# A change to a kernel

A Trainium2 kernel in raw Bass. Each change is traced through the code before it is run; then its result is given, and at the end why.

## The inputs

From the reference program:

~~~python
kernel_name = 'mk_adaln_d2_jaxref_r8_0e26ff'
~~~

The reference program's inputs, by name, type and shape:

~~~text
L0_attn_x: float32 [4, 1024, 128]
L0_attn_W_in: float32 [128, 512]
L0_attn_b_in: float32 [512]
L0_attn_conv_w: float32 [256, 1, 4]
L0_attn_conv_b: float32 [256]
L0_attn_A: float32 [256, 16]
L0_attn_C: float32 [256, 16]
L0_attn_Dp: float32 [256]
L0_attn_W_out: float32 [256, 128]
L0_attn_b_out: float32 [128]
L0_ffn_w_ln1: float32 [128]
L0_ffn_Wq: float32 [128, 1024]
L0_ffn_Wkva: float32 [128, 48]
L0_ffn_Wkvb: float32 [16, 512]
L0_ffn_Wo: float32 [1024, 128]
L0_ffn_w_ln2: float32 [128]
L0_ffn_Wgate: float32 [128, 8]
L0_ffn_expert_bias: float32 [8]
L0_ffn_Wg: float32 [8, 128, 64]
L0_ffn_Wu: float32 [8, 128, 64]
L0_ffn_Wd: float32 [8, 64, 128]
L0_ffn_sWg: float32 [1, 128, 64]
L0_ffn_sWu: float32 [1, 128, 64]
L0_ffn_sWd: float32 [1, 64, 128]
L0_c: float32 [4, 128]
L0_wmod: float32 [128, 768]
L1_attn_Wd_q_w: float32 [128, 64]
L1_attn_Wd_q_b: float32 [64]
L1_attn_Wu_q_w: float32 [64, 128]
L1_attn_Wu_q_b: float32 [128]
L1_attn_Wq_r_w: float32 [64, 128]
L1_attn_Wq_r_b: float32 [128]
L1_attn_Wk_r_w: float32 [128, 128]
L1_attn_Wk_r_b: float32 [128]
L1_attn_Wd_kv_w: float32 [128, 64]
L1_attn_Wd_kv_b: float32 [64]
L1_attn_Wu_k_w: float32 [64, 128]
L1_attn_Wu_k_b: float32 [128]
L1_attn_Wu_v_w: float32 [64, 128]
L1_attn_Wu_v_b: float32 [128]
L1_attn_Wo_w: float32 [128, 128]
L1_attn_Wo_b: float32 [128]
L1_ffn_Wr: float32 [128, 8]
L1_ffn_W1: float32 [8, 128, 512]
L1_ffn_b1: float32 [8, 512]
L1_ffn_W2: float32 [8, 512, 128]
L1_ffn_b2: float32 [8, 128]
L1_ffn_fw1: float32 [128, 512]
L1_ffn_fb1: float32 [512]
L1_ffn_fw2: float32 [512, 128]
L1_ffn_fb2: float32 [128]
L1_c: float32 [4, 128]
L1_wmod: float32 [128, 768]
~~~

## The kernel

This version passes the check below. Parts that the changes do not touch are left out, as marked.

~~~python
import numpy as np
from contextlib import ExitStack, contextmanager
import concourse.bass as bass
from concourse import mybir
F32 = mybir.dt.float32
BF16 = mybir.dt.bfloat16
ALU = mybir.AluOpType
ACT = mybir.ActivationFunctionType
AX = mybir.AxisListType
B, T, D = 4, 1024, 128
N = B * T
E = 256
NS = 16
H = 16
HG = 4
NG = H // HG
CH = 512
# ... lines 18 to 40 left out
def semaphore(nc, ctx, name):
    ctx.sems.append(nc.alloc_semaphore(name))
    return ctx.sems[-1]
def begin(nc, S, A):
    with stage(nc) as ctx:
        def sb(name, shape):
            return ctx.enter_context(nc.sbuf_tensor("b_" + name, shape, F32))
        def sem(name):
            return semaphore(nc, ctx, "b_" + name)
        cT, cs, wm = sb("cT", [D, 2, B]), sb("cs", [D, 2, B]), sb("wm", [D, 2, 6 * D])
        sign, mag = sb("sign", [D, B]), sb("mag", [D, B])
        xc, sq, rows = sb("xc", [D, N]), sb("sq", [D, N]), sb("rows", [D, 128])
# ... lines 53 to 60 left out
        def mod_cols(l):
            lo = (1 - l) * T
# ... lines 63 to 153 left out
def mean_rows(pe, S, ps, sq, b):
    for k in range(4):
        for c in range(2):
            h, q = 4 * (b // 2) + k, 2 * (b % 2) + c
            at = b * T + c * CH + k * 128
            last = pe.matmul(ps[32 * q:32 * q + 32, 0:128], S.mean_sel[:, h, :], sq[:, at:at + 128], start=(h == 0), stop=(h == 2 * B - 1))
    return last
def spread_rows(pe, S, ps, rows, pair):
    for k in range(4):
        for q in range(4):
            h, at = 4 * pair + k, pair * 2 * T + q * CH + k * 128
            last = pe.matmul(ps[:, at:at + 128], S.spread[32 * q:32 * q + 32, h, :], rows[32 * q:32 * q + 32, :], start=True, stop=True)
    return last
def layernorm(nc, S, l, kind, issue=None, absorb=False):
# ... lines 168 to 171 left out
        rows = ctx.enter_context(nc.sbuf_tensor(f"rows{l}{kind}", [D, 128], F32))
# ... lines 173 to 231 left out
def rmsnorm(nc, S, src, dst, weight, name, issue=None):
    with stage(nc) as ctx:
        sq = ctx.enter_context(nc.sbuf_tensor(f"sq_{name}", [D, N], F32))
        rows = ctx.enter_context(nc.sbuf_tensor(f"rows_{name}", [D, 128], F32))
        ps = ctx.enter_context(nc.psum_tensor(f"ps_{name}", [D, N], F32))
        squared, squared_dve, meansq, root, inverted, spread = [semaphore(nc, ctx, f"{name}_{x}") for x in
# ... lines 238 to 270 left out
def recurrent(nc, S, A):
    PAD = 3
    with ExitStack() as outer:
# ... lines 274 to 283 left out
        with stage(nc) as ctx:
            ROUNDS, TOLERANCE, STEPS, LOADS = 6, 1e-5, 64, 2 + 2 * 4 + 1
# ... lines 286 to 292 left out
            ps_last = ctx.enter_context(nc.psum_tensor("ps_last", [128, CH], F32))
            ps_y = [ps[1 + e // 2][:, (e % 2) * CH:(e % 2 + 1) * CH] for e in range(4)]
            ps_o = [ps[0][:, 0:CH], ps[0][:, CH:T], u[:, :], ps_last[:, :]]
            GROUP = [[(b, c) for c in range(2) for b in (odd, odd + 2)] for odd in range(2)]
            ORDER = (1, 0, 2, 3)
            loaded, padded, projected, evacuated, tapped, convolved, driven, stepped = [
                semaphore(nc, ctx, "ssm_" + x) for x in
                ("loaded", "padded", "projected", "evacuated", "tapped", "convolved", "driven", "stepped")]
            started, added, tanh_done, squared, residual, sloped, scanned, crossed, corrected = [
                semaphore(nc, ctx, "newton_" + x) for x in
# ... lines 303 to 305 left out
            read, skipped, gated_first, gated, out_ready, joined = [
                semaphore(nc, ctx, f"ssm_{x}") for x in ("read", "skipped", "gated_first", "gated", "out", "joined")]
            block = ctx.enter_context(nc.Block())
            @block.sync
            def _(sp):
# ... lines 311 to 313 left out
                for j in range(4):
                    for odd in range(2):
                        lo = 32 * j + NS * odd
# ... lines 317 to 523 left out
    def sb(name, shape):
        return ctx.enter_context(nc.sbuf_tensor("l_" + name, shape, F32))
# ... lines 526 to 532 left out
    W.count = 12
# ... lines 534 to 547 left out
def latent_scores(nc, S, A, xn):
    R, M, KT, NGR = 16, 17, T // 128, B * NG
    NQ, NOB, NB, PR, NFIRST = 3, 4, 3, 6, 6
    STEPS = [(c, kt, max(c * CH, kt * 128), (c + 1) * CH - max(c * CH, kt * 128)) for c in range(2) for kt in range(4 * c + 4)]
    NI = len(STEPS)
    FIRST = sum(s[0] == 0 for s in STEPS)
    DIAGONAL = [i for i, (c, kt, q0, _) in enumerate(STEPS) if q0 == kt * 128]
    ND = len(DIAGONAL)
    NORM_AT = FIRST
# ... lines 557 to 569 left out
    def beside_units(n):
# ... lines 571 to 573 left out
        at = {i: [] for i in range(0, NI, 2)}
# ... lines 575 to 588 left out
    units = [("q", 0, p, 0) for p in range(2)] + max_units(0, (0,))
# ... lines 590 to 593 left out
    TURN_FROM, SCORES_FROM = FIRST_HALF + 2, FIRST_HALF + 5
# ... lines 595 to 599 left out
    units = units[:SCORES_FROM]
# ... lines 601 to 603 left out
        for k, (key, _) in enumerate(places):
# ... lines 605 to 634 left out
    tiles = 0
# ... lines 636 to 655 left out
    with stage(nc) as ctx:
        def sb(name, shape, dt=F32):
            return ctx.enter_context(nc.sbuf_tensor("l_" + name, shape, dt))
        def sem(name):
            return semaphore(nc, ctx, "l_" + name)
        W = S.latent
        Wq, Wk, Wl, Wvo, cos, sin, one_row, mask = W.Wq, W.Wk, W.Wl, W.Wvo, W.cos, W.sin, W.one_row, W.mask
        Q = [sb(f"Q{i}", [128, 2, 2, CH]) for i in range(NQ)]
        Qh = [sb(f"Qh{i}", [128, 2, T], BF16) for i in range(2)]
        Ql = [sb(f"Ql{i}", [128, 2, T], BF16) for i in range(2)]
        K = [sb(f"K{i}", [128, T]) for i in range(2)]
        Kh = [sb(f"Kh{i}", [128, T], BF16) for i in range(2)]
        Kl = [sb(f"Kl{i}", [128, T], BF16) for i in range(2)]
        V = [sb(f"V{i}", [128, KT, M]) for i in range(B)]
        P = [sb(f"P{i}", [128, 2, CH]) for i in range(PR - 2)] + [W.early[:, k * 2 * CH:(k + 1) * 2 * CH].rearrange("p (a c) -> p a c", a=2) for k in range(2)]
# ... lines 671 to 677 left out
        m_half, m_neg = sb("m_half", [128, 2, 2, 2, KT]), [sb(f"m_neg{c}", [128, 2, 2, KT // 2]) for c in range(2)]
# ... lines 679 to 681 left out
        ps_o = ctx.enter_context(nc.psum_tensor("l_ps_o", [128, CH], F32))
        rows = sb("rows", [128, 128])
# ... lines 684 to 689 left out
        st_ready, consumed, selected, pv_done = sem("st_ready"), sem("consumed"), sem("selected"), sem("pv_done")
        m_ready, m_landed = sem("m_ready"), [sem("m_landed0"), sem("m_landed1")]
        m_turned = sem("m_turned")
        o_kept, sums_stored, flat_loaded, inverted = sem("o_kept"), sem("sums_stored"), sem("flat_loaded"), sem("inverted")
# ... lines 694 to 706 left out
        def _(sp):
# ... lines 708 to 720 left out
            def spread_sums(n):
# ... lines 722 to 731 left out
                at = 64 * (n % 2)
# ... lines 733 to 743 left out
        def _(pe):
            def tile(k):
                return ps_t[:, k % NB, :]
            def emit(u):
# ... lines 748 to 752 left out
                if kind == "max":
                    _, n, qt, p, lo, w = unit
# ... lines 755 to 796 left out
            def scores(n, i, p):
                c, kt, q0, w = STEPS[i]
# ... lines 799 to 809 left out
            def values(n, i):
                c, kt, q0, w = STEPS[i]
                pe.wait_ge(consumed, slot["s", n, i, 1] + 1)
                if i in DIAGONAL:
                    pe.wait_ge(selected, 2 * (n * ND + DIAGONAL.index(i) + 1))
                if kt == 0 and (n or i):
                    pe.wait_ge(o_kept, 2 * n + c)
                if i == 0 and n % NG == 0:
                    pe.wait_ge(tile_freed, v_tile[n // NG] + 1)
                final = i + 1 == NI or STEPS[i + 1][0] != c
                for j in range(HG):
                    last = pe.matmul(ps_o[32 * j:32 * j + M, q0 - c * CH:CH], V[n // NG][:, kt, :],
                                     P[(2 * (n * NI + i) + j // 2) % PR][:, j % 2, 0:w], start=(kt == 0), stop=final)
                last.then_inc(pv_done, 1)
# ... lines 824 to 840 left out
            def square_sums(b):
# ... lines 842 to 845 left out
                for k in range(4):
                    for c in range(2):
                        h, q, at = 4 * (b // 2) + k, 2 * (b % 2) + c, c * CH + k * 128
# ... lines 849 to 885 left out
            at = SCORES_FROM
# ... lines 887 to 963 left out
        def _(pool):
# ... lines 965 to 978 left out
            def part(u):
                if units[u][0] not in ("q", "k"):
                    return
                whole, high, low = place(u)
                pool.wait_ge(halved, turn_of[units[u]] + 1)
                pool.tensor_tensor(low, whole, high, ALU.subtract).then_inc(split, 1)
            def norm(w, c):
                cols, hi = slice(c * CH, (c + 1) * CH), 128 if w < 2 * B - 1 else 64
# ... lines 987 to 1009 left out
        def _(dve):
# ... lines 1011 to 1024 left out
            def take(u):
# ... lines 1026 to 1028 left out
                if kind == "max":
                    _, n, qt, p, lo, w = unit
# ... lines 1031 to 1041 left out
                if kind == "v":
                    dve.tensor_copy(V[x][:, :, 1:M], ps[:, 0:KT * R].rearrange("q (k r) -> q k r", r=R)).then_inc(tile_freed, 1)
# ... lines 1044 to 1057 left out
            def settle(h):
                tiles = slice(h % 2 * KT // 2, (h % 2 + 1) * KT // 2)
                dve.wait_ge(tile_freed, reduced_by[h])
                if h >= 2:
                    dve.wait_ge(m_turned, h - 1)
                dve.tensor_tensor(m_neg[h % 2][:, :, :, :], m_half[:, 0, :, :, tiles], m_half[:, 1, :, :, tiles], ALU.min).then_inc(m_ready, 1)
            def invert(n):
                dve.wait_ge(flat_loaded, 16 * (n + 1))
                dve.reciprocal(flat[n % 2][:, :], flat[n % 2][:, :]).then_inc(inverted, 1)
            def part_first(r):
                u = [u for u in range(len(units)) if turn_of.get(units[u]) == r][0]
                whole, high, low = place(u)
                dve.wait_ge(halved, r + 1)
                dve.tensor_tensor(low, whole, high, ALU.subtract).then_inc(split_first, 1)
            def divide_last(c):
                n, cols = NGR - 1, slice(c * CH, (c + 1) * CH)
# ... lines 1074 to 1083 left out
            ends = {t: x for x, t in reduced_by.items()}
            for u in range(len(units)):
                for n in range(1, NGR - 1):
                    if u == (3 * phase_from[n] + phase_from[n + 1]) // 4:
                        invert(n - 1)
# ... lines 1089 to 1094 left out
                if units[u][0] == "max" and tile_of[u] + 2 in ends:
                    settle(ends[tile_of[u] + 2])
            invert(NGR - 2)
# ... lines 1098 to 1101 left out
def head_weights(nc, ctx, S, A):
    def sb(name, shape):
        return ctx.enter_context(nc.sbuf_tensor("h_" + name, shape, F32))
# ... lines 1105 to 1109 left out
    W.count = 14
# ... lines 1111 to 1116 left out
    sp.dma_start(W.Wo[:, :, :], A["WoG1"].rearrange("p (g d) -> p g d", g=2)).then_inc(W.loaded, 16)
def head_attention(nc, S, A):
    M, KT, NGR, MP = 9, T // 128, B * NG, 3
    QP, KP = (0, 0, 0, 1, 1, 2), (0, 1, 2, 0, 1, 0)
# ... lines 1121 to 1127 stand in the diff
    for b in range(1, B):
        for k, (x, c) in enumerate(PROJECT):
            AT[(b - 1) * NG + k // 4, (1, 3, 9, 11)[k % 4]] = (x, b, c)
            SKIP.add(((b - 1) * NG + k // 4, (5, 7, 13, 15)[k % 4]))
    for b in range(B - 1):
        SKIP |= {((b + 1) * NG + g, i) for g in (2, 3) for i in (5,)}
# ... lines 1134 to 1140 stand in the diff
            if i in TURNS and 2 * n + 1 + TURNS.index(i) < 2 * NGR:
                order.append(("turn", 2 * n + 1 + TURNS.index(i)))
            order += [("s", n, i, p) for p in range(2)]
            if (n, i) in AT:
                order.append(AT[n, i])
    item = {x: k for k, x in enumerate(order)}
    sums1 = nc.dram_tensor("sums1", [NGR, 128, T], F32).ap()
    inv1 = nc.dram_tensor("inverse_sums1", [NGR, HG, T], F32).ap()
    with stage(nc) as ctx:
        def sb(name, shape, dt=F32):
            return ctx.enter_context(nc.sbuf_tensor("h_" + name, shape, dt))
        def sem(name):
            return semaphore(nc, ctx, "h_" + name)
        W = S.head
        Wd, bd, Wk, Wo, bv = W.Wd, W.bd, W.Wk, W.Wo, W.bv
        G = S.heads
        ct, a_, Q, K, V, loads = G.ct, G.a, G.Q, G.K, G.V, G.loads
        bo = sb("bo", [D, B])
        P = [sb(f"P{i}", [128, 2, CH]) for i in range(PR)]
        o = [sb(f"o{i}", [128, T]) for i in range(NOB)]
        packed = [sb(f"packed{i}", [128, T]) for i in range(2)]
        inv = [sb(f"inv{i}", [128, T]) for i in range(2)]
# ... lines 1163 to 1169 stand in the diff
        m_row = [sb(f"m_row{c}", [HG * MP * KT // 2, 128], BF16) for c in range(2)]
        ps_st = [ctx.enter_context(nc.psum_tensor(f"h_ps_st{i}", [128, 2, CH], F32)) for i in range(2)]
        ps_max = ctx.enter_context(nc.psum_tensor("h_ps_max", [128, NB, CH], F32))
        ps_o = ctx.enter_context(nc.psum_tensor("h_ps_o", [128, CH], F32))
        cleared, bias_made, bias_read = sem("cleared"), sem("bias_made"), sem("bias_read")
        st_ready, consumed, pv_done, queries_made = sem("st_ready"), sem("consumed"), sem("pv_done"), sem("queries_made")
        mixed, squared, row_inverted, shifted = [sem(x) for x in ("mixed", "squared", "row_inverted", "shifted")]
        max_ready, reduced, m_made, m_chain, m_split, m_turned = [
            sem(x) for x in ("max_ready", "reduced", "m_made", "m_chain", "m_split", "m_turned")]
        spread_last, normed_last, out_made, moved_last = [sem(x) for x in ("spread_last", "normed_last", "out_made", "moved_last")]
        m_landed = [sem("m_landed0"), sem("m_landed1")]
        o_kept, sums_stored, flat_loaded, inverted = sem("o_kept"), sem("sums_stored"), sem("flat_loaded"), sem("inverted")
        inv_stored, inv_loaded, normed, joined = sem("inv_stored"), sem("inv_loaded"), sem("normed"), sem("joined")
        o_packed = sem("o_packed")
        ln_made, ln_moved, ln_squared, ln_rows, ln_root, ln_inverted, ln_spread, ln_scaled, joined_last, ln_squared_early = [
            sem(x) for x in ("ln_made", "ln_moved", "ln_squared", "ln_rows", "ln_root", "ln_inverted", "ln_spread", "ln_scaled", "joined_last", "ln_squared_early")]
        LN_AT = {KT - 3: (0, 0), KT - 1: (0, 1), KT + 2: (1, 0), KT + 4: (1, 1)}
        ln_sq = [o[0][:, :], o[1][:, :]] + [P[k][:, :, :].rearrange("p a c -> p (a c)") for k in range(2)]
        ln_whole = [ps_st[k][:, :, :].rearrange("p a c -> p (a c)") for k in range(2)]
        ln_beside = ps_max[:, 1:3, :].rearrange("p a c -> p (a c)")
        block = ctx.enter_context(nc.Block())
        @block.sync
        def _(sp):
            def load(n):
                if n >= NBUF:
                    sp.wait_ge(pv_done, (n - NBUF + 1) * NI)
                load_part(sp, S, n, 1)
                load_part(sp, S, n, 0)
            def place_maxima(n, c):
                sp.wait_ge(consumed, item["turn", 2 * n + c] + 1)
                for j in range(HG):
                    lo, count = 64 * (j % 2) + D6, MP * KT // 2
                    sp.dma_start(Q[n % NBUF][lo:lo + MP, j // 2, c * CH:(c + 1) * CH].rearrange("x (k c) -> x k c", c=128),
                                 m_row[c][j * count:(j + 1) * count, :]).then_inc(m_landed[c], 16)
            def fetch_sums(n):
                sp.wait_ge(o_kept, 2 * n + 2)
# ... lines 1206 to 1210 left out
            def spread_sums(n):
# ... lines 1212 to 1214 left out
                if n >= 2 * NG:
                    sp.wait_ge(normed, 2 * (n // NG - 1))
                    sp.wait_ge(consumed, item["out", n // NG - 2, 1] + 1)
                if n:
                    sp.wait_ge(o_packed, 16 * n)
                at = 32 * (n % NG)
                sp.dma_start(inv[n // NG % 2][at:at + 32, :], inv1[n].unsqueeze(1).broadcast_to([HG, 8, T])).then_inc(inv_loaded, 16)
                sp.dma_start(packed[n // NG % 2][at:at + 32, :], sums1[n].rearrange("(j r) t -> j r t", r=32)[:, 0:8, :]).then_inc(o_packed, 16)
            place_maxima(0, 0)
            for n in range(NGR):
# ... lines 1225 to 1227 left out
                if n % NG < 2 and n // NG + 1 < B:
                    sp.wait_ge(consumed, item[("ka", "x")[n % NG], n // NG + 1, 1] + 1)
# ... lines 1230 to 1243 left out
                elif NGR - 5 < n < NGR - 1:
# ... lines 1245 to 1247 left out
        def _(pe):
            def free_slot(x):
                if x >= 2:
                    pe.wait_ge(consumed, x - 1)
                return ps_st[x % 2]
            def product(key):
                kind, b, c = key
                to = free_slot(item[key])[:, :, :].rearrange("p a c -> p (a c)")
# ... lines 1256 to 1259 left out
                elif kind == "ka":
                    last = pe.matmul(to[:, 0:CH], Wk[:, :], S.hT[:, batch(b, c)], start=True, stop=True)
                elif kind == "x":
                    pe.wait_ge(consumed, item["ct", b, c] + 1)
# ... lines 1264 to 1266 left out
                last.then_inc(st_ready, 1)
            def output(key):
                _, b, c = key
# ... lines 1270 to 1286 stand in the diff
                pe.transpose(to[0:HG * MP * KT // 2, 0, 0:64].bitcast(BF16), m_parts[h % 2][:, :, :, :].rearrange("p j x k -> p (j x k)"),
                             S.ident_bf[:, :]).then_inc(m_turned, 1)
            def scores(n, i, p):
                c, kt = i // KT, i % KT
                to = free_slot(item["s", n, i, p])
                if kt == 0 and p == 0:
                    pe.wait_ge(m_landed[c], 16 * HG * (n + 1))
                for a in range(2):
                    rows = slice(64 * a, 64 * a + D6 + MP)
# ... lines 1296 to 1310 stand in the diff
                if kind == "center":
                    last = center_batch(pe, S, to, b, (half,))
                elif kind == "rows":
                    pe.wait_ge(squared, b - 1)
                    last = batch_rows(pe, S, to, sq[b % 2], pieces)
                else:
                    pe.wait_ge(row_inverted, b - 1)
                    last = batch_spread(pe, S, to, rows[b % 2], pieces)
                if half:
                    last.then_inc(st_ready, 1)
            def idle_products(count):
                for _ in range(count):
                    pe.matmul(ps_o[:, 0:128], S.ident[:, :], W.cos[:, 0:128], start=True, stop=True)
# ... lines 1324 to 1330 stand in the diff
                  .then_inc(spread_last, 1)
            def out_last(c, last):
                cols = slice(c * CH, (c + 1) * CH)
                if last:
                    pe.wait_ge(normed_last, 2 * (c + 1))
                    pe.matmul(ps_max[:, 1 + c, :], Wo[:, 1, :], o[(NGR - 1) % NOB][:, cols], start=False, stop=True).then_inc(out_made, 1)
                else:
                    pe.wait_ge(normed, 2 * B)
                    pe.matmul(ps_max[:, 1 + c, :], Wo[0:96, 0, :], packed[(B - 1) % 2][0:96, cols], start=True, stop=False)
            def ln_center(to, b, c):
                pe.matmul(to, S.center[:, :], S.xT[:, batch(b, c)], start=True, stop=True).then_inc(ln_made, 1)
            def ln_center_early(b, c):
                k = 2 * b + c
# ... lines 1344 to 1350 stand in the diff
                q, h = 2 * (b % 2) + c, 4 * (b // 2)
                for k in range(4):
                    last = pe.matmul(to[32 * q:32 * q + 32, 0:128], S.mean_sel[:, h + k, :], ln_sq[b][:, c * CH + k * 128:c * CH + (k + 1) * 128],
                                     start=(start and k == 0), stop=(stop and k == 3))
                return last
            def ln_spread_rows(to, b):
                for k in range(4):
                    for c in range(2):
                        q, h = 2 * (b % 2) + c, 4 * (b // 2) + k
                        last = pe.matmul(to[:, c * CH + k * 128:c * CH + (k + 1) * 128], S.spread[32 * q:32 * q + 32, h, :],
                                         rows[b // 3][32 * q:32 * q + 32, :], start=True, stop=True)
# ... lines 1362 to 1402 stand in the diff
                    elif key:
                        product(key)
                        next_maxima()
                    if n == NGR - 1 and i == KT + 1:
                        spread_last_sums(0)
                    if n == NGR - 1 and i == NI - 3:
                        out_last(0, False)
# ... lines 1410 to 1416 stand in the diff
            pe.wait_ge(joined, 2 * (B - 1))
            pe.wait_ge(consumed, len(order))
            for c in range(2):
# ... lines 1420 to 1422 left out
            pe.wait_ge(o_kept, 2 * NGR)
            pe.wait_ge(ln_squared_early, 4)
            for c in range(2):
                ln_mean_rows(ps_o, 0, c, True, False)
            out_last(1, True)
            for c in range(2):
                ln_mean_rows(ps_o, 1, c, True, True)
# ... lines 1430 to 1432 left out
            ln_mean_rows(ps_o, 2, 0, False, True)
            ln_mean_rows(ps_o, 2, 1, False, True).then_inc(ln_rows, 1)
            pe.wait_ge(normed_last, 4)
            pe.wait_ge(ln_squared, 2)
            ln_mean_rows(ps_max[:, 0, :], 3, 0, True, True)
            pe.wait_ge(ln_squared, 3)
            ln_mean_rows(ps_max[:, 0, :], 3, 1, True, True).then_inc(ln_rows, 1)
# ... lines 1440 to 1448 left out
        def _(act):
            def evict(key):
                kind, b, c = key
                x, cols = item[key], slice(c * CH, (c + 1) * CH)
# ... lines 1453 to 1456 left out
                if kind == "ct":
                    act.activation(ct[:, cols], ps[:, 0:CH], ACT.Identity, bias=bd[:, 0:1]).then_inc(consumed, 1)
                elif kind == "ka":
                    act.activation(a_[1][:, cols], ps[:, 0:CH], ACT.Identity, bias=S.vec("Wk_r_b")).then_inc(consumed, 1)
                elif kind == "x":
                    move_keys_queries(act, S, ps, c, consumed)
                elif kind == "y":
                    act.wait_ge(queries_made, 2 * (b - 1) + c + 1)
                    move_values_queries(act, S, ps, b, c, consumed)
                else:
                    if b:
                        act.wait_ge(joined, 2 * b)
                    act.activation(moved[:, cols], ps[:, 0:CH], ACT.Identity, bias=bo[:, b:b + 1], scale=S.mod[:, 1, 2, b:b + 1]).then_inc(consumed, 1)
            def turned(h):
                act.wait_ge(m_turned, h + 1)
                if h >= 2:
                    act.wait_ge(m_landed[h % 2], 16 * HG * (h // 2))
                act.activation(m_row[h % 2][:, :], ps_st[item["turn", h] % 2][0:HG * MP * KT // 2, 0, 0:64].bitcast(BF16), ACT.Identity)\
                   .then_inc(consumed, 1)
            def keep(n, c):
                act.wait_ge(pv_done, n * NI + (c + 1) * KT)
                if n >= NOB:
                    act.wait_ge(sums_stored, 16 * (n - NOB + 1))
                act.activation(o[n % NOB][:, c * CH:(c + 1) * CH], ps_o[:, :], ACT.Identity).then_inc(o_kept, 1)
# ... lines 1481 to 1487 left out
            act.wait_ge(W.loaded, 16 * W.count)
            for kind, b in NORM:
                ps = ps_st[item[kind, b] % 2][:, :, :].rearrange("p a c -> p (a c)")
                if kind == "spread":
                    act.wait_ge(consumed, item[kind, b] + 1)
                    act.activation(S.hT[:, batch(b)], S.hT[:, batch(b)], ACT.Identity, bias=S.mod[:, 1, 0, b:b + 1]).then_inc(shifted, 1)
                    continue
                act.wait_ge(st_ready, item[kind, b] + 1)
                if kind == "center":
                    act.activation(xc[b % 2][:, :], ps, ACT.Identity).then_inc(consumed, 1)
# ... lines 1498 to 1532 left out
            act.activation(rows[0][:, :], ps_o[:, 0:128], ACT.Sqrt, bias=S.eps[:, 0:1]).then_inc(ln_root, 1)
            act.wait_ge(ln_rows, 2)
            act.activation(rows[1][64:128, :], ps_max[64:128, 0, 0:128], ACT.Sqrt, bias=S.eps[64:128, 0:1]).then_inc(ln_root, 1)
# ... lines 1536 to 1539 left out
        def _(pool):
            def norm(b, c):
                cols, hi = slice(c * CH, (c + 1) * CH), 128 if b < B - 1 else 96
                groups = hi // 32 + NG * b
                pool.wait_ge(inv_loaded, 16 * groups)
                pool.wait_ge(o_packed, 16 * groups)
                pool.tensor_tensor(packed[b % 2][0:hi, cols], packed[b % 2][0:hi, cols], inv[b % 2][0:hi, cols], ALU.mult).then_inc(normed, 1)
            def join(b):
                for c in range(2):
                    pool.wait_ge(consumed, item["out", b, c] + 1)
                    pool.tensor_tensor(S.xT[:, batch(b, c)], S.xT[:, batch(b, c)], moved[:, c * CH:(c + 1) * CH], ALU.add)\
                        .then_inc(joined, 1)
            def split(h):
                neg, rest, part = m_neg[h % 2], m_rest[h % 2], m_parts[h % 2]
                pool.wait_ge(m_made, h + 1)
# ... lines 1555 to 1564 left out
            for n in range(NGR):
# ... lines 1566 to 1576 left out
                if n % NG == 1 and b < B:
                    pool.wait_ge(consumed, item["x", b, 1] + 1)
# ... lines 1579 to 1581 left out
                if n % NG == 1 and b < B:
                    mix_turn(pool, S, b, 0, mixed, (b - 1) * MIX)
                    pool.wait_ge(consumed, item["y", b, 1] + 1)
# ... lines 1585 to 1587 left out
        def _(dve):
            dve.wait_ge(W.loaded, 16 * W.count)
            dve.wait_ge(bias_made, 1)
            dve.tensor_tensor(bo[:, 0:1], ps_o[:, 0:1], S.vec("Wo_b"), ALU.add).then_inc(bias_read, 1)
            dve.wait_ge(bias_read, 1)
            dve.memset(ps_o[:, :], 0.0).then_inc(cleared, 1)
            dve.tensor_scalar(bo[:, :], S.mod[:, 1, 2, :], bo[:, 0:1], None, ALU.mult).then_inc(bias_read, 1)
            def invert(n):
                dve.wait_ge(flat_loaded, 16 * (n + 1))
                dve.reciprocal(flat[n % 2][:, :], flat[n % 2][:, :]).then_inc(inverted, 1)
            def normalise(kind, b):
                if kind == "rows":
                    dve.wait_ge(consumed, item[kind, b] + 1)
                    dve.reciprocal(rows[b % 2][0:64, :], rows[b % 2][0:64, :]).then_inc(row_inverted, 1)
                elif kind == "spread":
                    dve.wait_ge(st_ready, item[kind, b] + 1)
                    dve.scalar_tensor_tensor(out=S.hT[:, batch(b)], in0=xc[b % 2][:, :], scalar=S.mod[:, 1, 1, b:b + 1],
# ... lines 1605 to 1615 stand in the diff
                if c == 0:
                    dve.wait_ge(normed, 2 * (B - 1))
                dve.reciprocal(inv[B % 2][:, cols], ps_max[:, 0, :]).then_inc(normed_last, 1)
                dve.wait_ge(normed_last, 2 * c + 1)
# ... lines 1620 to 1623 left out
            def ln_move(b, c):
# ... lines 1625 to 1627 left out
                dve.tensor_copy(S.hT[:, batch(b, c)], ps_max[:, 2, :]).then_inc(ln_moved, 1)
                dve.wait_ge(ln_moved, 2 * b + c + 1)
                dve.tensor_tensor(ln_sq[b][:, c * CH:(c + 1) * CH], S.hT[:, batch(b, c)], S.hT[:, batch(b, c)], ALU.mult).then_inc(ln_squared_early, 1)
            def ln_scale(k, b, ps):
# ... lines 1632 to 1651 stand in the diff
            divide_last(0)
            for c in range(2):
                ln_move(1, c)
# ... lines 1655 to 1664 left out
            for k, (b, ps) in enumerate(((0, ln_whole[0]), (1, ln_beside), (3, ln_whole[1]), (2, ln_whole[0]))):
                ln_scale(k, b, ps)
CAP = 320
NT = N // 128
X = 8
def route_weights(nc, ctx, S):
# ... lines 1671 to 1673 left out
    W.count = 5
# ... lines 1675 to 1681 left out
def route(nc, S, A, src, comb):
    name = "r0_"
    with stage(nc) as ctx:
        def sb(n, shape, dt=F32):
            return ctx.enter_context(nc.sbuf_tensor(name + n, shape, dt))
        def sem(n):
            return semaphore(nc, ctx, name + n)
# ... lines 1689 to 1711 left out
        def _(pool):
# ... lines 1713 to 1715 left out
            pool.wait_ge(GW.loaded, 16 * GW.count)
            pool.tensor_copy(GW.pick_b[:, :, :], GW.pick[:, :, :])
        @block.tensor
        def _(pe):
            pe.wait_ge(loaded, 16 * W.count)
# ... lines 1721 to 1806 left out
def head_state(nc, ctx, S):
    def sb(name, shape, dt=F32):
        return ctx.enter_context(nc.sbuf_tensor("h_" + name, shape, dt))
    G = S.heads = State()
    G.KT, G.NBUF, G.MIX = T // 128, 4, 16
# ... lines 1812 to 1816 left out
    G.Q = [sb(f"Q{i}", [128, 2, T], BF16) for i in range(G.NBUF)]
    G.K = [sb(f"K{i}", [128, 2, T], BF16) for i in range(G.NBUF)]
    G.V = [sb(f"V{i}", [128, G.KT, H, 9]) for i in range(2)]
    G.ones_set, G.q_stored, G.k_stored = [semaphore(nc, ctx, "h_" + x) for x in ("ones_set", "q_stored", "k_stored")]
    G.loads = [semaphore(nc, ctx, f"h_loads{i}") for i in range(G.NBUF)]
    G.swapped = [semaphore(nc, ctx, f"h_swapped{i}") for i in range(2)]
    G.q1 = nc.dram_tensor("q1_parts", [B, 6, 128, T], BF16).ap()
    G.k1 = nc.dram_tensor("k1_parts", [B, 6, 128, T], BF16).ap()
def swap_rows(eng, S, u):
    G = S.heads
    for k in range(4):
        eng.dma_start(G.b[u][k:128:4, :], G.a[u][k ^ 2:128:4, :]).then_inc(G.swapped[u], 16)
def mix_turn(eng, S, b, u, done, base):
    G, W = S.heads, S.head
    a, t = G.a[u], G.b[u]
    at = base + (1 - u) * (G.MIX // 2)
# ... lines 1833 to 1837 left out
def mix_split(eng, S, b, u, done, base):
    G = S.heads
    a, w, parts = G.a[u], G.u[u], G.parts[u]
    at = base + (1 - u) * (G.MIX // 2)
# ... lines 1842 to 1853 left out
def keep_parts(eng, S, b, u, done, count):
    G = S.heads
    eng.wait_ge(done, count)
    to, parts, at = (G.q1, G.k1)[u][b], G.parts[u], 0
# ... lines 1858 to 1861 left out
def load_part(eng, S, n, u):
    G = S.heads
# ... lines 1864 to 1870 left out
    G, W, cols = S.heads, S.head, slice(c * CH, (c + 1) * CH)
# ... lines 1872 to 1874 left out
    G, W, cols = S.heads, S.head, slice(c * CH, (c + 1) * CH)
    pe.matmul(ps[:, CH:2 * CH], W.Wu[:, 1, :], G.ct[0:64, cols], start=True, stop=True).then_inc(queries_made, 1)
    for t in range(4):
        last = pe.matmul(ps[:, t * 128:(t + 1) * 128], G.ct[64:128, c * CH + t * 128:c * CH + (t + 1) * 128], W.Wkv[64:128, 1, :],
                         start=True, stop=True)
    return last
def move_keys_queries(act, S, ps, c, freed):
    G, cols = S.heads, slice(c * CH, (c + 1) * CH)
# ... lines 1883 to 1885 left out
    G, cols = S.heads, slice(c * CH, (c + 1) * CH)
    act.activation(G.V[b % 2][:, c * 4:c * 4 + 4, :, 0:8], ps[:, 0:CH].rearrange("p (k h d) -> p k h d", h=H, d=8), ACT.Identity)
    act.activation(G.u[0][:, cols], ps[:, CH:2 * CH], ACT.Identity, bias=S.vec("Wu_q_b")).then_inc(freed, 1)
def center_batch(pe, S, ps, b, halves=range(2)):
    for c in halves:
        last = pe.matmul(ps[:, c * CH:(c + 1) * CH], S.center[:, :], S.xT[:, batch(b, c)], start=True, stop=True)
    return last
def batch_rows(pe, S, ps, sq, pieces=range(4)):
# ... lines 1894 to 1898 left out
def batch_spread(pe, S, ps, rows, pieces=range(4)):
# ... lines 1900 to 1904 left out
def gated_weights(nc, ctx, S):
    NP = X // 2
    def sb(name, shape, dt=F32):
        return ctx.enter_context(nc.sbuf_tensor("g_" + name, shape, dt))
# ... lines 1909 to 1914 left out
    W.count = 6
# ... lines 1916 to 1923 left out
def gated_experts(nc, S, A, xn, comb):
    NC = N // CH
    NP = X // 2
    STEPS = NC * NP
    W, G, HW = S.gated, S.heads, S.head
    shift, scale = 0, 1
    guests = []
    for b in range(2):
        at = (2 * b + 2) * NP
# ... lines 1933 to 1938 left out
    for at, x, b in guests:
        calls.setdefault(at, []).append((x, b))
    with stage(nc) as ctx:
        def sb(name, shape, dt=F32):
            return ctx.enter_context(nc.sbuf_tensor("g_" + name, shape, dt))
        def sem(name):
            return semaphore(nc, ctx, "g_" + name)
        def psum(name, count=2):
            return [ctx.enter_context(nc.psum_tensor(f"g_{name}{i}", [128, CH], F32)) for i in range(count)]
        act_g, prod = [[sb(f"{x}{i}", [128, CH]) for i in range(2)] for x in ("act", "prod")]
        xc, sq, rows = sb("xc", [D, T]), sb("sq", [D, T]), sb("rows", [D, 128])
        ps_g, ps_u, ps_w, ps_o = psum("ps_g"), psum("ps_u"), psum("ps_w", 1)[0], psum("ps_o", 1)[0]
# ... lines 1951 to 2092 left out
        def _(dve):
# ... lines 2094 to 2113 left out
            def invert(b):
                dve.wait_ge(guest_freed, index["rows", b] + 1)
                dve.reciprocal(rows[0:64, :], rows[0:64, :]).then_inc(inverted, 1)
# ... lines 2117 to 2135 left out
    S.y_rows = nc.dram_tensor("y_rows", [2 * N + X * CAP, D], F32).ap()
    S.zero = ctx.enter_context(nc.sbuf_tensor("zero", [128, T], F32))
    S.rows_cleared, S.zero_set = semaphore(nc, ctx, "rows_cleared"), semaphore(nc, ctx, "zero_set")
    S.rows_count = 2 * N // T
# ... lines 2140 to 2144 left out
    def sb(name, shape):
        return ctx.enter_context(nc.sbuf_tensor("c_" + name, shape, F32))
# ... lines 2147 to 2162 left out
def capacity_experts(nc, S, A):
    F, NC, KN = 4, N // CH, 2 * NT
    SLOTS = X * CAP
    ST, NBLK, NV, NEARLY = SLOTS // 128, 8, 5, 6
    I32 = mybir.dt.int32
    TILES = [[j for j in range(ST) if max(j * 128, e * CAP) < min(j * 128 + 128, e * CAP + CAP) and j * 128 + 127 >= e * CAP
              and (j * 128 >= e * CAP or e == 0)] for e in range(X)]
    PIECES = [[(j, max(0, e * CAP - j * 128), min(128, e * CAP + CAP - j * 128))
               for j in range(ST) if max(j * 128, e * CAP) < min(j * 128 + 128, e * CAP + CAP)] for e in range(X)]
    ITEMS = [("fb", c) for c in range(NEARLY)] + [("e", e) for e in range(X)] + [("fb", c) for c in range(NEARLY, NC)]
    item = {x: k for k, x in enumerate(ITEMS)}
    x_rows = nc.dram_tensor("x_rows", [N, D], F32).ap()
    f_mask = nc.dram_tensor("f_mask", [1, N], BF16).ap()
    with stage(nc) as ctx:
        def sb(name, shape, dt=F32):
            return ctx.enter_context(nc.sbuf_tensor("c_" + name, shape, dt))
        def psum(name):
            return ctx.enter_context(nc.psum_tensor("c_" + name, [128, CH], F32))
        def sem(name):
            return semaphore(nc, ctx, "c_" + name)
# ... lines 2183 to 2187 left out
        rows = sb("rows", [128, NT * D])
        G = rows[:, 0:ST * D].rearrange("p (j d) -> p j d", d=D)
# ... lines 2190 to 2198 left out
        elig, count, over, slot = [sb(x, [128, X, NT]) for x in ("elig", "count", "over", "slot")]
        base, s, rest = sb("base", [128, X]), sb("s", [128, 2, NT]), sb("rest", [128, 2, NT])
        s_int, j_int, p_int = [sb(x, [128, KN], I32) for x in ("s_int", "j_int", "p_int")]
        j_b, p_b, hot_j, V = sb("j_b", [128, KN], BF16), sb("p_b", [128, KN], BF16), sb("hot_j", [128, KN, ST], BF16), sb("V", [128, NV, KN], BF16)
# ... lines 2203 to 2220 left out
        paired = [sem("paired_by_pool"), sem("paired_by_dve")]
# ... lines 2222 to 2228 left out
        def _(sp):
# ... lines 2230 to 2237 left out
            for c in range(NC):
                for k in range(2):
                    lo = k * N + c * CH
# ... lines 2241 to 2246 left out
        def _(pe):
# ... lines 2248 to 2254 left out
            def up(k, half):
# ... lines 2256 to 2260 left out
                else:
                    if half == 0:
                        pe.wait_ge(x_kept, x + 1)
                    lo = (x * CAP) % (10 * 128)
# ... lines 2265 to 2296 left out
            def invert(q):
                if q == 0:
                    pe.wait_ge(rows_kept, NT // 4)
                    pe.wait_ge(weighted, NV - 2)
                pe.wait_ge(hot_made, q + 1)
                for m in range(q * KN // NBLK, (q + 1) * KN // NBLK):
                    last = pe.matmul(ps_t[0][:, 0:NV * ST], hot_p[:, m, :], J[:, m, :, :].rearrange("p v j -> p (v j)"), start=(m == 0), stop=(m == KN - 1))
                last.then_inc(inverted, 1)
# ... lines 2305 to 2436 left out
        def _(dve):
# ... lines 2438 to 2520 left out
            def keep_x(e):
                lo = (TILES[e][0] * 128) % (10 * 128)
# ... lines 2523 to 2567 left out
    S = State()
    with ExitStack() as ctx:
        S.xT = ctx.enter_context(nc.sbuf_tensor("xT_sb", [D, N], F32))
        S.hT = ctx.enter_context(nc.sbuf_tensor("hT", [D, N], F32))
        S.vecs = ctx.enter_context(nc.sbuf_tensor("vecs_sb", [D, NVEC], F32))
        S.mod = ctx.enter_context(nc.sbuf_tensor("mod", [D, 2, 6, B], F32))
        S.mean = ctx.enter_context(nc.sbuf_tensor("mean_mat", [D, D], F32))
        S.mean_sel = ctx.enter_context(nc.sbuf_tensor("mean_sel_sb", [D, 8, 32], F32))
        S.spread = ctx.enter_context(nc.sbuf_tensor("spread_sb", [D, 8, D], F32))
        S.ident = ctx.enter_context(nc.sbuf_tensor("ident_sb", [D, D], F32))
        S.ident_bf = ctx.enter_context(nc.sbuf_tensor("ident_bf", [D, D], BF16))
        S.center = ctx.enter_context(nc.sbuf_tensor("center_mat", [D, D], F32))
        S.eps = ctx.enter_context(nc.sbuf_tensor("eps", [D, 1], F32))
# ... lines 2581 to 2607 left out
def layout(i):
# ... lines 2609 to 2613 left out
        return np.concatenate(a, axis=-1).astype(np.float32)
    def paired(a):
# ... lines 2616 to 2652 left out
def constants():
# ... lines 2654 to 2659 left out
    def paired(a):
# ... lines 2661 to 2694 left out
~~~

## The check

Each version is built for the chip and then run in the instruction-level simulator with its race detector on. The run must end, and the outputs must be finite and agree with the reference within bounds. A version can fail by a data race, a semaphore race, a deadlock, NaN or inf, wrong values, a read of memory that it has not written, or a refusal by the build. The simulator fills memory that was never written with NaN and refuses most reads of bytes that still belong to an earlier tile. The race detector takes semaphore waits and drains, with what follows from them, as order. Queue order serves between TensorE's matmuls and transposes, except in the row-tile case below; on another engine it does not order a compute instruction's write after an earlier compute instruction's read, whatever the distance. It also counts as data races, when nothing orders them, two engines on one PSUM bank and 32-partition quadrant, reads included; two matmuls from different row tiles of one tiling mode into one bank and quadrant; and two Pool instructions in which different Q7 cores both read or both write the same 16 partitions, the cores being counted from each operand's start partition. A wait on an engine's compute instruction covers its earlier compute instructions. Most reads of SBUF or PSUM bytes last written under another tensor's name are refused, padding included.

## Change 1, to the kernel above

~~~diff
--- before.py
+++ after.py
@@ -1121,7 +1121,9 @@
     D6 = 8 * len(QP)
     NI, NPAIR = 2 * KT, KT * HG
     HALF = NPAIR // 2
-    LEAD, TURNS, INVERT_AT = 8, (6, 14), 8
+    TILES, UNITS = 2 * NPAIR, 2 * (2 * NPAIR * NGR // 3) + 1
+    LEAD, TURNS, INVERT_AT = 32, (6, 14), 8
+    BEAT = ((0, 2, 3), (0, 2, 3), (1, 2))
     NB, PR, NBUF, NOB, NLOAD, MIX = 3, 4, 4, 4, 4, 16
     PROJECT = [(x, c) for x in ("ka", "ct", "x", "y") for c in range(2)]
     AT, SKIP = {}, set()
@@ -1134,7 +1136,13 @@
         AT[(b + 1) * NG + 2, 2] = ("out", b, 0)
         AT[(b + 1) * NG + 3, 2] = ("out", b, 1)
     NORM = [(x, b) for x in ("center", "rows", "spread") for b in (2, 3)]
-    NORM_AT = {2 * k: x for k, x in enumerate(NORM)}
+    NORM_AT = {k + k // 3: (NORM[k // 2], k % 2) for k in range(2 * len(NORM))}
+    NORM_AFTER = {k + 2: x for k, (x, half) in NORM_AT.items() if half}
+    def unit_of(t):
+        return 2 * (t // 3) + t % 3 // 2
+    def tiles_of(k):
+        t = 3 * (k // 2) + 2 * (k % 2)
+        return range(t, t + 1) if k % 2 or k == UNITS - 1 else range(t, t + 2)
     order = NORM + [("turn", 0)]
     for n in range(NGR):
         for i in range(NI):
@@ -1163,7 +1171,7 @@
         xc, sq, rows = o[NOB - 2:], inv, [sb(f"rows{b}", [D, 128]) for b in range(2)]
         flat = [sb(f"flat{i}", [128, HG * T // 128]) for i in range(2)]
         moved = sb("moved", [D, T])
-        m_half = sb("m_half", [128, 2, HG, KT])
+        m_tiles = sb("m_tiles", [128, 3 * TILES])
         m_neg = [sb(f"m_neg{c}", [128, HG, KT // 2]) for c in range(2)]
         m_rest = [sb(f"m_rest{c}", [128, HG, KT // 2]) for c in range(2)]
         m_parts = [sb(f"m_parts{c}", [128, HG, MP, KT // 2], BF16) for c in range(2)]
@@ -1270,17 +1278,17 @@
                 to = free_slot(item[key])
                 pe.wait_ge(normed, 2 * (b + 1))
                 pe.matmul(to[:, 0, :], Wo[:, 0, :], packed[b % 2][:, c * CH:(c + 1) * CH], start=True, stop=True).then_inc(st_ready, 1)
-            def maxima(n, u):
-                if u == 0:
-                    pe.wait_ge(loads[n % NBUF], 16 * NLOAD * (n // NBUF + 1))
-                qt, p, lo = u // 4, (u // 2) % 2, (u % 2) * CH
-                t = 2 * (n * NPAIR + u)
-                if t + 2 > NB:
-                    pe.wait_ge(reduced, t + 2 - NB)
-                for a in range(2):
-                    rows = slice(64 * a, 64 * a + D6)
-                    pe.matmul(ps_max[:, (t + a) % NB, :], Q[n % NBUF][rows, p, qt * 128:(qt + 1) * 128],
-                              K[n % NBUF][rows, p, lo:lo + CH], start=True, stop=True).then_inc(max_ready, 1)
+            def maxima(k):
+                if k >= 2:
+                    pe.wait_ge(reduced, k - 1)
+                for t in tiles_of(k):
+                    n, u, a = t // TILES, t // 2 % NPAIR, t % 2
+                    if u == 0:
+                        pe.wait_ge(loads[n % NBUF], 16 * NLOAD * (n // NBUF + 1))
+                    qt, p, lo, rows = u // 4, (u // 2) % 2, (u % 2) * CH, slice(64 * a, 64 * a + D6)
+                    last = pe.matmul(ps_max[:, t % NB, :], Q[n % NBUF][rows, p, qt * 128:(qt + 1) * 128],
+                                     K[n % NBUF][rows, p, lo:lo + CH], start=True, stop=True)
+                last.then_inc(max_ready, 1)
             def turn(h):
                 to = free_slot(item["turn", h])
                 pe.wait_ge(m_split, h + 1)
@@ -1296,15 +1304,17 @@
                     last = pe.matmul(to[:, a, :], K[n % NBUF][rows, p, kt * 128:(kt + 1) * 128],
                                      Q[n % NBUF][rows, p, c * CH:(c + 1) * CH], start=True, stop=True)
                 last.then_inc(st_ready, 1)
-            def values(n, i):
-                kt, b, g = i % KT, n // NG, n % NG
-                pe.wait_ge(consumed, item["s", n, i, 1] + 1)
-                if kt == 0 and (n or i):
-                    pe.wait_ge(o_kept, 2 * n + i // KT)
+            def values(n, i, side):
+                kt, b, g, cols = i % KT, n // NG, n % NG, slice(side * CH // 2, (side + 1) * CH // 2)
+                if side == 0:
+                    pe.wait_ge(consumed, item["s", n, i, 1] + 1)
+                    if kt == 0 and (n or i):
+                        pe.wait_ge(o_kept, 2 * n + i // KT)
                 for j in range(HG):
-                    last = pe.matmul(ps_o[32 * j:32 * j + M, :], V[b % 2][:, kt, g * HG + j, :],
-                                     P[(2 * (n * NI + i) + j // 2) % PR][:, j % 2, :], start=(kt == 0), stop=(kt == KT - 1))
-                last.then_inc(pv_done, 1)
+                    last = pe.matmul(ps_o[32 * j:32 * j + M, cols], V[b % 2][:, kt, g * HG + j, :],
+                                     P[(2 * (n * NI + i) + j // 2) % PR][:, j % 2, cols], start=(kt == 0 and side == 0), stop=(kt == KT - 1 and side == 1))
+                if side:
+                    last.then_inc(pv_done, 1)
             def normalise(kind, b, half):
                 to = free_slot(item[kind, b])[:, :, :].rearrange("p a c -> p (a c)")
                 pieces = range(2 * half, 2 * half + 2)
@@ -1324,7 +1334,7 @@
             def spread_last_sums(c):
                 pe.wait_ge(o_kept, 2 * (NGR - 1) + c + 1)
                 if c == 0:
-                    pe.wait_ge(reduced, 2 * NPAIR * NGR)
+                    pe.wait_ge(reduced, UNITS)
                 else:
                     pe.wait_ge(normed_last, 2)
                 pe.matmul(ps_max[:, 0, :], W.sums[:, :], o[(NGR - 1) % NOB][:, c * CH:(c + 1) * CH], start=True, stop=True)\
@@ -1344,7 +1354,7 @@
                 if k:
                     pe.wait_ge(ln_moved, k)
                 else:
-                    pe.wait_ge(reduced, 2 * NPAIR * NGR)
+                    pe.wait_ge(reduced, UNITS)
                     pe.wait_ge(joined, 2 * (B - 2))
                 ln_center(ps_max[:, 2, :], b, c)
             def ln_mean_rows(to, b, c, start, stop):
@@ -1362,41 +1372,44 @@
                 last.then_inc(ln_spread, 1)
             pe.wait_ge(W.loaded, 16 * W.count)
             pe.matmul(ps_o[:, 0:1], Wo[:, 0, :], bv[:, 0:1], start=True, stop=True).then_inc(bias_made, 1)
-            for u in range(HALF):
-                maxima(0, u)
-                if u == 0:
+            for k in range(unit_of(TILES // 2 - 1) + 1):
+                maxima(k)
+                if k == 0:
                     pe.wait_ge(cleared, 1)
-                if u in NORM_AT:
-                    normalise(*NORM_AT[u], 0)
-                elif u - 1 in NORM_AT:
-                    normalise(*NORM_AT[u - 1], 1)
+                if k in NORM_AT:
+                    normalise(*NORM_AT[k][0], NORM_AT[k][1])
                 else:
                     idle_products(2)
             idle_products(12)
             turn(0)
-            for u in range(HALF, HALF + LEAD):
-                maxima(0, u)
+            for k in range(unit_of(TILES // 2 - 1) + 1, LEAD):
+                maxima(k)
                 idle_products(2)
-            pairs = iter(range(HALF + LEAD, NGR * NPAIR))
+            units = iter(range(LEAD, UNITS))
             def next_maxima():
-                v = next(pairs, None)
-                if v is not None:
-                    maxima(v // NPAIR, v % NPAIR)
+                k = next(units, None)
+                if k is not None:
+                    maxima(k)
             for n in range(NGR):
                 for i in range(NI):
                     if i in TURNS and 2 * n + 1 + TURNS.index(i) < 2 * NGR:
                         turn(2 * n + 1 + TURNS.index(i))
                     key = AT.get((n, i))
-                    follows = (n, i - 1) in AT
+                    beat = BEAT[(n * NI + i) % 3]
                     scores(n, i, 0)
-                    if follows:
+                    if 0 in beat or (n, i - 1) in AT:
                         next_maxima()
                     scores(n, i, 1)
-                    if not follows and (n, i) not in SKIP:
+                    if 1 in beat:
                         next_maxima()
                     if n + i:
-                        values(n if i else n - 1, (i - 1) % NI)
-                    next_maxima()
+                        values(n if i else n - 1, (i - 1) % NI, 0)
+                    if (2 in beat or key) and (n, i) not in SKIP:
+                        next_maxima()
+                    if n + i:
+                        values(n if i else n - 1, (i - 1) % NI, 1)
+                    if 3 in beat or key:
+                        next_maxima()
                     if key and key[0] == "out":
                         output(key)
                         next_maxima()
@@ -1410,7 +1423,8 @@
                         out_last(0, True)
                     if n == NGR - 1 and i in LN_AT:
                         ln_center_early(*LN_AT[i])
-            values(NGR - 1, NI - 1)
+            for side in range(2):
+                values(NGR - 1, NI - 1, side)
             pe.wait_ge(ln_moved, 4)
             out_last(1, False)
             spread_last_sums(1)
@@ -1605,11 +1619,14 @@
                                              in1=ps_st[item[kind, b] % 2][:, :, :].rearrange("p a c -> p (a c)"),
                                              op0=ALU.mult, op1=ALU.mult).then_inc(consumed, 1)
             def settle(n, c):
-                h, tiles = 2 * n + c, slice(c * KT // 2, (c + 1) * KT // 2)
-                dve.wait_ge(reduced, 2 * NPAIR * n + 2 * HALF * (c + 1))
+                h, at = 2 * n + c, TILES * (n % 3) + TILES // 2 * c
+                dve.wait_ge(reduced, unit_of(TILES * n + TILES // 2 * (c + 1) - 1) + 1)
                 if h >= 2:
                     dve.wait_ge(m_split, h - 1)
-                dve.tensor_tensor(m_neg[c][:, :, :], m_half[:, 0, :, tiles], m_half[:, 1, :, tiles], ALU.min).then_inc(m_made, 1)
+                tiles = m_tiles[:, at:at + TILES // 2].rearrange("x (k p s a) -> x p a k s", k=KT // 2, p=2, s=2)
+                for p in range(2):
+                    last = dve.tensor_tensor(m_neg[c][:, 2 * p:2 * p + 2, :], tiles[:, p, :, :, 0], tiles[:, p, :, :, 1], ALU.min)
+                last.then_inc(m_made, 1)
             def divide_last(c):
                 n, cols = NGR - 1, slice(c * CH, (c + 1) * CH)
                 dve.wait_ge(spread_last, c + 1)
@@ -1632,20 +1649,19 @@
                 dve.wait_ge(ln_spread, k + 1)
                 dve.scalar_tensor_tensor(out=S.hT[:, batch(b)], in0=S.hT[:, batch(b)], scalar=S.mod[:, 1, 4, b:b + 1],
                                          in1=ps, op0=ALU.mult, op1=ALU.mult).then_inc(ln_scaled, 1)
-            for n in range(NGR):
-                for u in range(NPAIR):
-                    qt, p, half = u // 4, (u // 2) % 2, u % 2
-                    if n >= 2 and u == INVERT_AT:
-                        invert(n - 2)
-                    for a in range(2):
-                        t = 2 * (n * NPAIR + u) + a
-                        dve.wait_ge(max_ready, t + 1)
-                        dve.tensor_reduce(m_half[:, half, 2 * p + a, qt:qt + 1], ps_max[:, t % NB, :], AX.X, ALU.max, negate=True)\
-                           .then_inc(reduced, 1)
-                    if n == 0 and u - 3 in NORM_AT:
-                        normalise(*NORM_AT[u - 3])
-                    if u % HALF == HALF - 1:
-                        settle(n, u // HALF)
+            for k in range(UNITS):
+                t, count = tiles_of(k)[0], len(tiles_of(k))
+                at = t % (3 * TILES)
+                dve.wait_ge(max_ready, k + 1)
+                dve.tensor_reduce(m_tiles[:, at:at + count], ps_max[:, t % NB:t % NB + count, :], AX.X, ALU.max, negate=True).then_inc(reduced, 1)
+                if k in NORM_AFTER:
+                    normalise(*NORM_AFTER[k])
+                for h in range(2 * NGR):
+                    if k == unit_of(TILES // 2 * (h + 1) - 1):
+                        settle(h // 2, h % 2)
+                for m in range(2, NGR):
+                    if k == unit_of(TILES * m) + INVERT_AT:
+                        invert(m - 2)
             invert(NGR - 2)
             for c in range(2):
                 ln_move(0, c)
~~~

### Trace

**Step 1, hunks.**
- Constants: TILES=64, UNITS=2*341+1=683, LEAD=32, BEAT.
- NORM_AT rekeyed; NORM_AFTER, unit_of and tiles_of added.
- m_half is replaced by the ring m_tiles, [128,192] F32.
- maxima(k): one or two tiles in ps_max, waits on reduced, one max_ready per unit.
- values: two column halves of ps_o, one pv_done.
- `reduced` thresholds become UNITS (twice).
- Prologue and main-loop placement of maxima, normalise and values.
- Tail: the last values is issued in two halves.
- settle: new view of m_tiles, two tensor_tensor.
- DVE loop: one reduce per unit, with normalise, settle and invert placed by k.

**Step 2, units.** Unit 0 holds tiles 0,1 (banks 0,1); unit 1 tile 2 (bank 2); unit 2 tiles 3,4 (banks 0,1); unit 42 tiles 63,64; unit 682 tile 1023 alone. All 1024 tiles occur once. `pe.wait_ge(reduced, k - 1)` means units 0..k-2 are reduced, so unit k's banks (last used by k-2) are free. Successive tiles of one bank come from opposite row tiles, and the same wait orders them. Two tiles of one unit go to different banks. One increment on the last matmul suffices: the Trainium skill's tensor engine page says matmuls complete in program order across tiles.

**Step 3, reduce.** The input is `ps_max[:, t % NB:t % NB + count, :]`, either 0:2 or 2:3 (0:1 in unit 682); the output is [128,count]. VectorE may read several banks in one instruction. In the ring, even units start at multiples of 3, at most 189, so 190 is never passed and nothing crosses 192.

**Step 4, settle.** t = 8qt+4p+2s+a, which is `(k p s a)`. `tiles[:, p, :, :, 0]` is [128,2,4], as is m_neg[c][:, 2p:2p+2, :], head 2p+a as before. The minimum over s matches the old halves. Its wait for h=0 is unit_of(31)+1=21, covering unit 20 (tiles 30,31). h=1 waits 43, h=31 waits 683. The read follows the writes by that wait.

**Step 5, ring reuse.** May a reduce overwrite a tile that settle still reads? DVE queue order does not settle this. The chain is m_made, Pool split, m_split, `pe.wait_ge(m_split, h + 1)` in turn(h), later maxima, max_ready, reduce. Tile 192 is issued around group 2; turns 0 and 1 are issued by (0,6). The gap stays above a group even late. Ordered.

**Step 6, prologue.** NORM order is center2, center3, rows2, rows3, spread2, spread3. PE places halves at k=0,1 / 2,4 / 5,6 / 8,9 / 10,12 / 13,14. DVE acts after units 3,6,8,11,14,16. spread2 at k=10 waits row_inverted 1, given after unit 8, already issued. spread3 at k=13 waits 2, given after unit 11. spread3's slot needs consumed 4 and turn(0) needs 5, given after unit 14. PE loops k=0..20, and settle(0,0) runs after unit 20, so turn(0) can proceed. No cycle.

**Step 7, values.** Side 0 at kt=0 has start=True, side 1 start=False. Does side 1 add to an old group? The Trainium skill's PSUM page says the first matmul's flag clears bits over the whole 2 KiB bank for its quadrants; side 1's columns therefore overwrite. Each j has its own quadrant and its own start. Nothing writes ps_o between the halves; maxima go to ps_max. Later kt accumulate on both halves. `if side: last.then_inc(pv_done, 1)` keeps 16 increments per group and covers side 0. The o_kept and consumed waits on side 0 precede side 1.

**Step 8, pacing.** The beat gives 8 units per 3 iterations. Keys add one by product, one more if the key or its follower falls on beat type 2; SKIP takes one. Net drift: groups 0,1,4,5,8,9 give 2,3,3,3,3,2; groups 6 and 11 one each; group 14 one. That is 18 units ahead before group 12. turn(1) at (0,6) needs 43 units, with over 48 issued. turn(2) at (0,14) needs 63, with 73 issued. The units run out in group 14, before `reduced` UNITS is waited at (15,5).

**Step 9, invert.** DVE stops after reducing K=unit_of(64m)+8 until flat_loaded serves group m-2; PE then stops at K+3. Is group m-2 finished by then? m=13: K=562; before group 12 the units issued number 512+32+18=562, so 562..564 go in (12,0) and 565 in (12,1), after values(11,15). m=14: K=605, K+3=608 in (13,1), again after values(12,15). m=15: K=648, K+3=651 in (14,1). Each stop comes after the matmuls that it depends on, though narrowly; before, it came around i=8. For m=13 and 14 the stop lies between scores(·,1,0) and scores(·,1,1). It would close a cycle only if ScalarE placed keep after the second exponential of i=1, or if SP placed fetch_sums(m-2) after place_maxima(m-1,1). Those placements are left out, so no cycle is shown.

**Step 10, loads.** Drift also brings tile 64(n+1) forward, to about (n-1,13). `load` waits pv_done (n-NBUF+1)*NI, several groups old by then. For group 12 the projections end at (9,11), before tile 768 around (10,13). SP's calling order is left out.

**Step 11, remainder.** invert(14) stands after settle(31), so turn(31) is served first. m_neg reuse keeps `dve.wait_ge(m_split, h - 1)`. m_tiles adds 512 bytes per partition in place of m_half; the total cannot be formed.

**Step 12, weighing.** No race, value error or certain deadlock follows from printed lines. The riskiest new access is side 1 of ps_o without start, closed by `start=(kt == 0 and side == 0)` clearing the bank. The remaining risk is the narrow invert stall of step 9. The forecast is a pass.

Verdict before the run: it passes the check (chance of passing: 73 in 100).

### Result

The version passed the check.

## Why change 1 passed

A near version failed with a data race:

~~~text
PsumBankConflict: PSUM bank conflict (core 0): PE WRITE(h_ps_max) and the earlier DVE READ(h_ps_max) both use PSUM bank 5, partitions 0-31, and nothing orders them: the earlier instruction is DVE instruction #1777 and engine PE is only synchronized with DVE instructions through #1775.
Prior Instruction I-24166 : DVE TensorReduce wait:S[h_max_ready]>=2 out=[dt.float32@h_m_pieces_set:[[384, 128], [1, 3]]] in=[dt.float32@h_ps_max_set:[[1536, 128], [256, 3], [1, 256]]] op=AluOpType.max axis=AxisListType.X negate=True  update:S[h_reduced]++1
[cut]
~~~

From that version to this one (the hunks that bear on the fault; 6 others are left out):

~~~diff
--- before.py
+++ after.py
@@ -1139,6 +1139,9 @@
     NORM_AT = {k + k // 3: (NORM[k // 2], k % 2) for k in range(2 * len(NORM))}
     NORM_AFTER = {k + 2: x for k, (x, half) in NORM_AT.items() if half}
-    def unit_of(piece):
-        return piece // 3
+    def unit_of(t):
+        return 2 * (t // 3) + t % 3 // 2
+    def tiles_of(k):
+        t = 3 * (k // 2) + 2 * (k % 2)
+        return range(t, t + 1) if k % 2 or k == UNITS - 1 else range(t, t + 2)
     order = NORM + [("turn", 0)]
     for n in range(NGR):
@@ -1278,24 +1279,15 @@
                 pe.wait_ge(normed, 2 * (b + 1))
                 pe.matmul(to[:, 0, :], Wo[:, 0, :], packed[b % 2][:, c * CH:(c + 1) * CH], start=True, stop=True).then_inc(st_ready, 1)
-            def maximum(t, lo, hi):
-                n, u, a = t // (2 * NPAIR), t // 2 % NPAIR, t % 2
-                if u == 0:
-                    pe.wait_ge(loads[n % NBUF], 16 * NLOAD * (n // NBUF + 1))
-                qt, p, at = u // 4, (u // 2) % 2, (u % 2) * CH
-                rows = slice(64 * a, 64 * a + D6)
-                pe.matmul(ps_max[:, t % NB, lo:hi], Q[n % NBUF][rows, p, qt * 128:(qt + 1) * 128],
-                          K[n % NBUF][rows, p, at + lo:at + hi], start=True, stop=True).then_inc(max_ready, 1)
             def maxima(k):
                 if k >= 2:
                     pe.wait_ge(reduced, k - 1)
-                t = 3 * k // 2
-                if k == UNITS - 1:
-                    maximum(t, 0, CH)
-                elif k % 2 == 0:
-                    maximum(t + 1, 0, CH // 2)
-                    maximum(t, 0, CH)
-                else:
-                    maximum(t, CH // 2, CH)
-                    maximum(t + 1, 0, CH)
+                for t in tiles_of(k):
+                    n, u, a = t // TILES, t // 2 % NPAIR, t % 2
+                    if u == 0:
+                        pe.wait_ge(loads[n % NBUF], 16 * NLOAD * (n // NBUF + 1))
+                    qt, p, lo, rows = u // 4, (u // 2) % 2, (u % 2) * CH, slice(64 * a, 64 * a + D6)
+                    last = pe.matmul(ps_max[:, t % NB, :], Q[n % NBUF][rows, p, qt * 128:(qt + 1) * 128],
+                                     K[n % NBUF][rows, p, lo:lo + CH], start=True, stop=True)
+                last.then_inc(max_ready, 1)
             def turn(h):
                 to = free_slot(item["turn", h])
@@ -1321,5 +1313,5 @@
                 for j in range(HG):
                     last = pe.matmul(ps_o[32 * j:32 * j + M, cols], V[b % 2][:, kt, g * HG + j, :],
-                                     P[(2 * (n * NI + i) + j // 2) % PR][:, j % 2, cols], start=(kt == 0), stop=(kt == KT - 1))
+                                     P[(2 * (n * NI + i) + j // 2) % PR][:, j % 2, cols], start=(kt == 0 and side == 0), stop=(kt == KT - 1 and side == 1))
                 if side:
                     last.then_inc(pv_done, 1)
@@ -1660,18 +1650,16 @@
                 dve.scalar_tensor_tensor(out=S.hT[:, batch(b)], in0=S.hT[:, batch(b)], scalar=S.mod[:, 1, 4, b:b + 1],
                                          in1=ps, op0=ALU.mult, op1=ALU.mult).then_inc(ln_scaled, 1)
-            whole = ps_max[:, :, :].rearrange("p x c -> p (x c)")
             for k in range(UNITS):
-                lo, count = 3 * k, min(3, PIECES * NGR - 3 * k)
-                dve.wait_ge(max_ready, min(2 * k + 2, 2 * UNITS - 1))
-                dve.tensor_reduce(m_pieces[:, lo % (3 * PIECES):lo % (3 * PIECES) + count],
-                                  whole[:, k % 2 * WIDE:k % 2 * WIDE + count * CH // 2].rearrange("p (x c) -> p x c", x=count),
-                                  AX.X, ALU.max, negate=True).then_inc(reduced, 1)
+                t, count = tiles_of(k)[0], len(tiles_of(k))
+                at = t % (3 * TILES)
+                dve.wait_ge(max_ready, k + 1)
+                dve.tensor_reduce(m_tiles[:, at:at + count], ps_max[:, t % NB:t % NB + count, :], AX.X, ALU.max, negate=True).then_inc(reduced, 1)
                 if k in NORM_AFTER:
                     normalise(*NORM_AFTER[k])
                 for h in range(2 * NGR):
-                    if k == unit_of(PIECES * h // 2 + PIECES // 2 - 1):
+                    if k == unit_of(TILES // 2 * (h + 1) - 1):
                         settle(h // 2, h % 2)
                 for m in range(2, NGR):
-                    if k == unit_of(PIECES * m) + INVERT_AT:
+                    if k == unit_of(TILES * m) + INVERT_AT:
                         invert(m - 2)
             invert(NGR - 2)
~~~

It holds because no two consecutive units share a bank of `ps_max`. `tiles_of` gives even units two whole tiles in banks 0 and 1 of `ps_max` (the last, unit 682, only tile 1023 in bank 0), odd units one tile in bank 2. The guard `pe.wait_ge(reduced, k - 1)` covers units up to k-2 only, so unit k may be written while unit k-1 is being reduced. That is safe only with disjoint banks.

The near version cut units at half banks: `maximum(t + 1, 0, CH // 2)` in an even unit and `maximum(t, CH // 2, CH)` in the next, both in the middle bank. Its message names a TensorReduce waiting `S[h_max_ready]>=2`, with three runs of 256: unit 0. The excerpt does not name the PE write, but the printed lines leave only unit 1's first matmul: it has no `reduced` wait, unit 1's other matmul goes to the last bank, and units from 2 on wait for unit 0's reduce. Four `ps_st` banks come first, so bank 5 fits the middle bank. The deciding rule is in the message and the PSUM page: two engines on one bank and quadrant collide even on disjoint columns.

The near version also had `start=(kt == 0)` on both halves of `ps_o`. By the PSUM page, side 1's start clears side 0's bits, so kt=1 would overwrite side 0's first product: wrong values, not run. `start=(kt == 0 and side == 0)` prevents it.

On a chip. No chip run of this version is shown, and a pass in the simulator leaves that open.

The trace in hindsight. The forecast was right. Step 2 decided it ("so unit k's banks (last used by k-2) are free"), with step 7 for `ps_o`.

Step 8 is false in "turn(2) at (0,14) needs 63": unit_of(95)=63, so `settle` waits for 64 units; with 73 issued, the conclusion stands.

Step 6 is loose in "DVE acts after units 3,6,8,11,14,16": the VectorE `normalise` has branches for "rows" and "spread" only, so its calls for "center" after units 3 and 6 do nothing. The order found there is unaffected.

Step 10 overstates "several groups old by then": `load(n + 1)` waits for group n-3, whose last values are issued in (n-2,0), just under two groups before (n-1,13).

Step 9 is false in "For m=13 and 14 the stop lies between scores(·,1,0) and scores(·,1,1)". For m=14, unit 608 falls in (13,1), beat (1, 2), so it follows both scores. Only m=13 stops between them.

Steps 9 and 10 rested on left-out ScalarE and SP placements. The pass settles in the simulator the doubts about the invert stall and SP's load order; the doubt about SBUF space is settled by the build.

To carry over. When PSUM work is regrouped into units guarded by a wait that trails by two, check that consecutive units share no bank and quadrant, even on disjoint columns. When an accumulation is split by columns in one bank and quadrant and the parts are open at once, check that only its first matmul there carries the start flag.
